# A change to a kernel

A Trainium2 kernel in raw Bass. Each change is traced through the code before it is run; then its result is given, and at the end why.

## The inputs

The reference program's inputs, by name, type and shape:

~~~text
L0_attn_x: float32 [4, 1024, 256]
L0_attn_Wqkvg: float32 [1024, 256]
L0_attn_bqkvg: float32 [1024]
L0_attn_wave_frequency: float32 [16]
L0_attn_wave_damping: float32 [16]
L0_attn_wave_phase: float32 [16]
L0_attn_field_coupling: float32 [16, 16]
L0_attn_Wout: float32 [256, 256]
L0_attn_bout: float32 [256]
L0_ffn_w_gate: float32 [704, 256]
L0_ffn_w_up: float32 [704, 256]
L0_ffn_w_down: float32 [256, 704]
L1_attn_w_qkv: float32 [256, 768]
L1_attn_w_out: float32 [256, 256]
L1_attn_b_out: float32 [256]
L1_ffn_Wr: float32 [256, 8]
L1_ffn_Wg: float32 [8, 256, 512]
L1_ffn_Wu: float32 [8, 256, 512]
L1_ffn_Wd: float32 [8, 512, 256]
L1_ffn_Sg: float32 [256, 512]
L1_ffn_Su: float32 [256, 512]
L1_ffn_Sd: float32 [512, 256]
~~~

## The kernel

This version passes the check below. Parts that the changes do not touch are left out, as marked.

~~~python
import concourse.bass as bass
from concourse import mybir
from contextlib import ExitStack
F32 = mybir.dt.float32
F32R = mybir.dt.float32r
BF16, F16 = mybir.dt.bfloat16, mybir.dt.float16
U32, U16 = mybir.dt.uint32, mybir.dt.uint16
ALU = mybir.AluOpType
ACT = mybir.ActivationFunctionType
AX = mybir.AxisListType
P = 128
B, N, D = 4, 1024, 256
T = B * N
NT = T // P
TB = N // P
KD = D // P
NCH = T // 512
CH = 512
HEADS, G = 16, 512
HD = D // HEADS
LAST = G - 2
# ... lines 22 to 25 left out
C_ID, C_IOTA, C_CAUSAL, C_CHAN = 0, 128, 640, 896
C_HALF = 912
C_EPS = 920
C_TRI, C_ONE, C_DOWN = 928, 1056, 1184
C_TOKEN = 1192
C_END = 1224
FF = 704
FFP = 768
# ... lines 34 to 41 left out
GROUPS = ((DIRECT, 8),) + tuple((i, min(i + 4, NE)) for i in range(8, NE, 4))
STAGES = 6
PARTS = 2 * (2 * KD * EH + EH // P * D) // (2 * D)
SLOTS = 3
AHEAD = 2
RX = 6
ORDER = ((0, 1, 6, 7, 4, 5, 2, 3), (4, 5, 2, 3, 0, 1, 6, 7))
COLUMN = (0, 1, 6, 7, 2, 3, 4, 5)
FEATURE = ((1, 5, 3), (3, 5, 1))
NP = NT // 2
EARLY_AT = 76 * 1024
TOP = 133 * 1024
BLK = 16
BELOW_ONE = 1 - 2.0 ** -24
MAGIC = 1.0625 * 2.0 ** 22
XB, HB = 2 * D // BLK, 2 * FF // BLK
# ... lines 58 to 63 stand in the diff
    return c // 2 * 3 + h if isinstance(c, int) else (c - h) + (c - h) // 2 + h
def build(nc, cst, xT, x, wqkvgT, wave_cols, bias_cols, coupling_rows, woutT, bout, wgu_rows, wd_rows, wqk_T, wo_rows, bo, wr, experts, out):
    ctx = ExitStack()
    with ctx:
# ... lines 68 to 72 left out
            t = nc.alloc_sbuf_tensor_at(name, shape, dt, offset=base + place["at"])
# ... lines 74 to 76 left out
        def sem(name):
            return ctx.enter_context(nc.semaphore(name))
        arena = ctx.enter_context(nc.sbuf_tensor("arena", [P, 206 * 1024 // 4], F32))
        base = nc.sbuf_base - 206 * 1024
        PS = ctx.enter_context(nc.psum_tensor("PS", [P, 8, 512], F32))
        X = sb("X", [P, NT, D])
        C = sb("C", [P, C_END])
        ident = C[:, C_ID:C_ID + P]
        st6 = sb("st6", [P, 8, 6])
        mv = sb("mv", [P, 8, 2])
# ... lines 87 to 95 left out
        xraw = sb("xraw", [P, 2, KD, CH])
        xh, xl = sb("xh", [P, 2, KD, CH], F32R), sb("xl", [P, 2, KD, CH], F32R)
        eq, rq, eg, ek, rk = (sb(n, [P, 2, CH]) for n in ("eq", "rq", "eg", "ek", "rk"))
        qf, kf = sb("qf", [P, 2, CH]), sb("kf", [P, 2, CH])
        features_end = place["at"]
        MC = sb("MC", [P, KD, D])
        we = [sb("we_0", [P, 2 * FFP])]
        QG = sb("QG", [P, KD, 2, N])
        DEP = sb("DEP", [P, KD, CH])
        dsum = sb("dsum", [P, KD, 2])
        cosA, sinA, cosB, sinB = (sb(n, [P, KD, CH]) for n in ("cosA", "sinA", "cosB", "sinB"))
        F1, F2, S1, S2 = (sb(n, [P, KD, CH]) for n in ("F1", "F2", "S1", "S2"))
        Y = sb("Y", [P, KD, CH])
        y_end = place["at"]
        wm, wes = sb("wm", [P, 2 * FFP], BF16), sb("wes", [P, 2, 2 * FFP // BLK])
        place["at"] = y_end + 4 * KD * CH
        gcol = sb("gcol", [P, KD])
        wave_at = place["at"] + 4 * KD * N
        Wv = sb("Wv", [P, 2, KD, N])
# ... lines 115 to 118 left out
        wc = sb("wc", [P, 3, KD])
        bc = sb("bc", [P, 8])
        nbc = sb("nbc", [P, 2])
        ob, obr = sb("ob", [2, D]), sb("obr", [2, 2, D], F32R)
        onr = sb("onr", [2, P], F32R)
        nmr = sb("nmr", [P, 8])
        sm = sb("sm", [P, 24, KD])
# ... lines 126 to 197 left out
        inner = [nc.alloc_sbuf_tensor_at(f"inner{c}", [P, 4, CH], F32, offset=base + place["at"] - 8 * 1024 * (3 - c)) for c in range(AHEAD)]
# ... lines 199 to 251 left out
        d_raw2 = sem("d_raw_on")
        xt_kept, d_lx, p_dev, high_part = (sem("d_" + n) for n in ("xt_kept", "lx", "p_dev", "high_part"))
        (ld_c, ld_wq, ld_wc, ld_x, ld_wo, ld_cp, ld_x0, ld_x1, s_out) = (
            sem(n) for n in ("ld_c", "ld_wq", "ld_wc", "ld_x", "ld_wo", "ld_cp", "ld_x0", "ld_x1", "s_out"))
        ld_xc = (ld_x0, ld_x1)
        (wq_hi, wq_lo, x_hi, x_lo, proj, act_q, dve_a, dve_v, act_s, dve_s, turns_done, pe_s) = (
            sem(n) for n in ("wq_hi", "wq_lo", "x_hi", "x_lo", "proj", "act_q", "dve_a", "dve_v",
                             "act_s", "dve_s", "turns_done", "pe_s"))
# ... lines 260 to 266 stand in the diff
            hi, lo = ((WGh[:, g], WGl[:, g]) if g < 4 else
                      (WD[:, 3 * (g - 4):3 * (g - 3)].rearrange("p a c -> p (a c)"), None))
# ... lines 269 to 276 left out
        def _(sp):
            sp.dma_start(wraw[:], wqkvgT).then_inc(ld_wq, 16)
            for h in range(2):
# ... lines 280 to 289 stand in the diff
                    sp.dma_start(xraw[:, h], xT[:, :, bass.ds((2 * b + h) * CH, CH)]).then_inc(ld_xc[h], 16)
            sp.wait_ge(proj, 8 * 2 * B)
            sp.dma_start(wrow[:], wd_rows).then_inc(ld_b2, 16)
            sp.wait_ge(ln_done, B)
            sp.dma_start(cw[:, 0:2], wqk_T).then_inc(c_ld, 16)
            sp.dma_start(cw[:, 2], wo_rows).then_inc(c_ld, 16)
            sp.dma_start(ob2[:], bo.partition_broadcast(P)).then_inc(c_ld, 16)
            sp.wait_ge(b_ln, NP)
            sp.dma_start(shared_raw[:], experts[E]).then_inc(d_raw, 16)
# ... lines 299 to 332 left out
        def _(act):
# ... lines 334 to 346 left out
            act.wait_ge(dve_s, 1)
            for m in range(KD):
                act.activation(cpe[:, m], cpl[:, m], ACT.Exp, bias=cs[:, 0, m:m + 1], accum_out=cs[:, 1, m:m + 1]).then_inc(act_s, 1)
            act.wait_ge(ld_wc, 32)
            act.activation(sm[:, 0], wc[:, 1], ACT.Abs)
            act.drain()
            act.activation(sm[:, 1], sm[:, 0], ACT.Exp, scale=-1.0)
# ... lines 354 to 407 stand in the diff
                    if i % 3 == 0:
                        act.drain()
                    act.activation(deviant[:, i % 3], X[:, b * TB + i], ACT.Copy, scale=1.0 / D, accum_out=mv[:, i, 0:1])
                act.drain()
                act.activation(rstd[:], mv[:, :, 0], ACT.Copy, scale=-(D ** -0.5))
                act.drain()
            def variances(b):
                for i in range(TB):
                    if i % 3 == 0:
                        act.drain()
                    last_ = act.activation(deviant[:, i % 3], X[:, b * TB + i], ACT.Square, scale=D ** -0.5, bias=rstd[:, i:i + 1], accum_out=mv[:, i, 1:2])
                last_.then_inc(mv_done, 1)
            def attention_normalise(b):
                act.wait_ge(rs_done, b + 1)
                for i in range(TB):
                    last_ = act.activation(X[:, b * TB + i], X[:, b * TB + i], ACT.Identity, scale=rstd[:, i:i + 1], bias=nmr[:, i:i + 1])
                last_.then_inc(ln_done, 1)
# ... lines 425 to 444 left out
            def weights_high(g):
                act.wait_ge(wt, g + 1)
                act.activation(weights[g][0], weights[g][2], ACT.Copy).then_inc(wt_hi, 1)
            def x_size(u, par):
                act.wait_ge(xq_n, u + 1)
                act.activation(bm[:, par], bx[:, par], ACT.Abs, scale=MAGIC).then_inc(xq_m, 1)
            def h_size(v, par):
# ... lines 452 to 460 stand in the diff
            act.preload_act_table(ACT.Silu)
            weights_high(3)
            def x_high(u, par):
                act.wait_ge(xt, u + 1)
                wait(act, gu, 2 * (u - 1))
                act.activation(bxh[:, par].rearrange("p t k c -> p (t k c)"), PS[:, 4], ACT.Copy).then_inc(xt_hi, 1)
# ... lines 467 to 475 left out
            def normalise(v, par):
                act.wait_ge(b_rs, v + 1)
                for i in range(2):
                    last_ = act.activation(X[:, 2 * v + i], X[:, 2 * v + i], ACT.Identity, scale=brs[:, par, i:i + 1], bias=bnm[:, par, i:i + 1])
                last_.then_inc(b_ln, 1)
            def step(u, par):
# ... lines 482 to 491 left out
                if live(u, 1, NP + 1):
# ... lines 493 to 498 stand in the diff
            attention_normalise(1)
# ... lines 500 to 512 stand in the diff
            step(NP - 2, 0)
            step(NP - 1, 1)
            act.wait_ge(c_ld, 48)
            act.activation(cwh[:].rearrange("p a k c -> p (a k c)"), cw[:].rearrange("p a k c -> p (a k c)"), ACT.Copy).then_inc(c_whi, 1)
            def fold_high():
                for j in range(2):
                    act.wait_ge(c_wp, j + 1)
                    act.activation(QKh[:, j].rearrange("p k c -> p (k c)"), PS[:, 2 + j], ACT.Copy, scale=(SCALE, 1.0)[j]).then_inc(c_whi, 1)
# ... lines 521 to 544 left out
            def normalise_chunk(c, h):
                act.wait_ge(c_rs, c + 1)
                for i in range(4):
                    last_ = act.activation(X[:, 4 * c + i], X[:, 4 * c + i], ACT.Identity, scale=crs[:, h, i:i + 1], bias=cnm[:, h, i:i + 1])
# ... lines 549 to 693 left out
        def _(pool):
# ... lines 695 to 704 left out
            def inverse_deviation(b):
                pool.wait_ge(mv_done, b + 1)
                wait(pool, ln_done, b)
                pool.tensor_tensor(rstd[:], mv[:, :, 1], C[:, C_EPS:C_EPS + TB], ALU.add)
                pool.tensor_tensor(nmr[:], zrow[:, 0:TB], mv[:, :, 0], ALU.subtract)
                pool.drain()
                pool.tensor_tensor(rstd[:], rstd[:], C[:, C_HALF:C_HALF + TB], ALU.pow)
                pool.drain()
                pool.tensor_tensor(nmr[:], nmr[:], rstd[:], ALU.mult).then_inc(rs_done, 1)
            with pool.Fori(1, B - 1) as b:
                inverse_deviation(b - 1)
            def dequantise(dst, x_, s_, n, done):
                pool.tensor_tensor(dst.rearrange("p (b e) -> p b e", e=BLK), x_.rearrange("p (b e) -> p b e", e=BLK),
                                   s_.unsqueeze(2).to_broadcast([P, n // BLK, BLK]), ALU.mult).then_inc(done, 1)
            def x_grid(u, par):
                pool.wait_ge(xq_a, u + 1)
# ... lines 721 to 727 stand in the diff
                wait(pool, ht, 2 * v - 2)
                for i in range(2):
                    half = slice(i * FF, (i + 1) * FF)
# ... lines 731 to 741 left out
            def step(u, par):
                if live(u, -1, NP - 2):
                    x_grid(u + 2, par)
                if live(u, 3, NP + 3):
                    deviation(u - 3, 1 - par)
# ... lines 747 to 759 stand in the diff
            for u in range(NP - 2, NP + 1):
                step(u, u % 2)
            pool.wait_ge(c_ld, 48)
            def add_bias(c, h):
                pool.wait_ge(c_xt, c + 1)
                rows = X[:, bass.ds(4 * c, 4)]
                pool.tensor_tensor(rows, rows, ob2[:, :].unsqueeze(1).to_broadcast([P, 4, D]), ALU.add).then_inc(c_bias, 1)
# ... lines 767 to 800 left out
            def split_part(e, n):
                place_, half, cols = (e + 2) % SLOTS, n % 2, slice(n // 2 * 2 * D, (n // 2 + 1) * 2 * D)
# ... lines 803 to 805 left out
                else:
                    pool.wait_ge(high_part, PARTS // 2 * (e - 2) + n // 2 + 1)
                    last_ = pool.tensor_tensor(lo, raw, hi.bitcast(F32), ALU.subtract)
# ... lines 809 to 813 left out
            def keep(g):
                first, end = GROUPS[g]
# ... lines 816 to 870 left out
            def deviation4(n, first, end, strips=slice(0, 4), done=d_rs):
                chunks, width = slice(first, end), strips.stop - strips.start
                eps, half = (C[:, at:at + width].unsqueeze(1).to_broadcast([P, end - first, width]) for at in (C_EPS, C_HALF))
# ... lines 874 to 896 left out
        def _(dve):
# ... lines 898 to 925 left out
            dve.tensor_scalar(S1[:], F1[:], ROUND, ROUND, ALU.add, ALU.subtract)
            dve.drain()
# ... lines 928 to 954 stand in the diff
                    dve.scalar_tensor_tensor(qf[:, m], eq[:, m], 1.0, rq[:, m], ALU.min, ALU.add).then_inc(dve_a, 1)
            def keys(c):
# ... lines 957 to 1019 stand in the diff
                dve.drain()
                dve.reciprocal(sm[:, 12], sm[:, 12])
# ... lines 1022 to 1060 stand in the diff
                dve.tensor_tensor(dsum[:, :, 0:1], dsum[:, :, 0:1], DEP[:, :, G - 1:G], ALU.add)
                for S in (S1, S2):
                    dve.tensor_tensor(S[:, :, spare], S[:, :, before], sm[:, 18].unsqueeze(2), ALU.mult)
# ... lines 1064 to 1072 left out
                dve.tensor_tensor(F1[:, :, last], S1[:, :, last], cosB[:, :, last], ALU.mult)
                dve.tensor_tensor(F2[:, :, last], S2[:, :, last], sinB[:, :, last], ALU.mult)
                dve.drain()
# ... lines 1076 to 1090 stand in the diff
                dve.wait_ge(ld_x, 16)
                for i in range(first, end):
# ... lines 1093 to 1107 stand in the diff
                dve.tensor_reduce(s_, blocks(src), AX.X, ALU.max, apply_absolute_value=True)
            def scales(s_, inv):
# ... lines 1110 to 1117 left out
            def to_grid(x_, m_, done):
                dve.scalar_tensor_tensor(x_, m_, MAGIC, x_, ALU.max, ALU.add)
                dve.drain()
                dve.scalar_tensor_tensor(x_, m_, MAGIC, x_, ALU.max, ALU.subtract).then_inc(done, 1)
# ... lines 1122 to 1134 left out
            def h_scaled(v, par):
                over_scale(hx[:, par], hv[:].rearrange("p i c -> p (i c)"), qinv[:, XB:], q_scaled)
# ... lines 1137 to 1181 stand in the diff
            dve.wait_ge(ln_done, 1)
# ... lines 1183 to 1190 stand in the diff
            weights_low(3)
            def x_low(u, par):
                dve.wait_ge(xt_hi, u + 1)
                dve.tensor_tensor(bxl[:, par].rearrange("p t k c -> p (t k c)"), PS[:, 4],
                                  bxh[:, par].rearrange("p t k c -> p (t k c)").bitcast(F32), ALU.subtract).then_inc(xt_lo, 1)
            def residual(v):
                wait(dve, b_rs, v - 1)
                dve.wait_ge(down, 2 * v + 2)
                rows = X[:, bass.ds(2 * v, 2)]
                dve.tensor_tensor(rows, PS[:, 7].rearrange("p (t d) -> p t d", d=D), rows, ALU.add).then_inc(b_sum, 1)
            def statistics(v, par):
# ... lines 1202 to 1205 left out
                for i in range(2):
                    last_ = dve.bn_aggr(bmv[:, par, i], st6[:, i])
                last_.then_inc(b_mv, 1)
# ... lines 1209 to 1212 left out
            def step(u, par, weights=False):
                has_x, has_h = live(u, -1, NP - 2), live(u, 1, NP + 1)
# ... lines 1215 to 1220 stand in the diff
                    part = slice(0 if has_x else XB, XB + HB if has_h else XB)
                    scales(qsc[:, par, part], qinv[:, part])
                if has_x:
                    x_scaled(u + 2, par)
                if has_h:
                    h_scaled(u - 1, 1 - par)
# ... lines 1227 to 1233 stand in the diff
                    to_grid(wq1[:], wq2[:], q_grid)
                if live(u, 3, NP + 3):
                    residual(u - 3)
# ... lines 1237 to 1245 left out
            dve.wait_ge(ld_b2, 16)
            largest(wsc[:], wrow[:])
# ... lines 1248 to 1260 stand in the diff
            step(NP - 1, 1)
            dve.wait_ge(c_whi, 1)
            dve.tensor_tensor(cwl[:].rearrange("p a k c -> p (a k c)"), cw[:].rearrange("p a k c -> p (a k c)"),
                              cwh[:].rearrange("p a k c -> p (a k c)").bitcast(F32), ALU.subtract).then_inc(c_wlo, 1)
            def fold_low():
                for j in range(2):
                    dve.wait_ge(c_whi, j + 2)
                    dve.scalar_tensor_tensor(QKl[:, j].rearrange("p k c -> p (k c)"), PS[:, 2 + j], (SCALE, 1.0)[j],
                                             QKh[:, j].rearrange("p k c -> p (k c)").bitcast(F32), ALU.mult, ALU.subtract).then_inc(c_wlo, 1)
            step_pair = step
            def x_low(c, h):
                dve.wait_ge(c_xhi, halves(c, h) + 1)
                dve.tensor_tensor(XTl[:, h, :, P:], PS[:, 0:2], XTh[:, h, :, P:].bitcast(F32), ALU.subtract).then_inc(c_xlo, 1)
                if h == 1:
                    dve.tensor_copy(XTl[:, 1, :, 0:P], XTl[:, 0, :, CH:].bitcast(F32)).then_inc(c_xlo, 1)
# ... lines 1276 to 1307 left out
            def statistics_chunk(c, h):
# ... lines 1309 to 1311 left out
                for i in range(4):
                    last_ = dve.bn_aggr(cmv[:, h, i], st6[:, i])
# ... lines 1314 to 1347 left out
            def x_low(n, h, rows):
                dve.wait_ge(d_xhi, n + 1)
                dve.tensor_tensor(DTl[:, h], rows, DTh[:, h].bitcast(F32), ALU.subtract).then_inc(d_xlo, 1)
# ... lines 1351 to 1493 left out
            def gated(c, part):
                if part == 0:
                    dve.wait_ge(d_gr[c], 16 * (8 if c < NCH - 1 else 4))
                dve.drain()
                for t in range(2 * (part % 2), 2 * (part % 2) + 2):
                    at = 4 * c + t
                    dve.scalar_tensor_tensor(X[:, at], gathered[c][:, part // 2, t], gate[:, part // 2, at:at + 1], X[:, at], ALU.mult, ALU.add)
# ... lines 1501 to 1586 left out
            dve.tensor_scalar(X[:, at], X[:, at], rstd4[:, last, 3:4], nmr4[:, last, 3:4], ALU.mult, ALU.add).then_inc(d_last, 1)
        @block.tensor
        def _(pe):
            def three(out_, wh, wl, vh, vl, first, last_):
# ... lines 1591 to 1600 stand in the diff
                        wait(pe, (act_q, act_g, act_k)[j // 2], KD * (c - 1) + j % 2 + 1)
# ... lines 1602 to 1623 stand in the diff
                    mm.then_inc(proj, 1)
            def couple(b, c, first=0, end=CH):
                pe.wait_ge(mix_scaled, KD)
                for m in range(KD):
                    pe.wait_ge(act_q, KD * c + m + 1)
                    for k in range(KD):
                        mm = pe.matmul(PS[:, m, first:end], MC[:, k, m * P:(m + 1) * P], Y[:, k, first:end], start=k == 0, stop=k == KD - 1)
                    mm.then_inc(coup, 1)
# ... lines 1632 to 1648 left out
            for k in range(KD):
                pe.wait_ge(act_q, k + 1)
                for m in range(KD):
                    t = pe.transpose(PS[:, k, m * P:(m + 1) * P], QG[:, m, 1, CH + k * P:CH + (k + 1) * P], ident)
                t.then_inc(pe_s, 1)
# ... lines 1654 to 1662 stand in the diff
                    out_project(b - 1)
            def weights_transpose(g):
# ... lines 1665 to 1668 left out
                for j in range(6):
                    if g < 4:
                        src = we[g // 2][:, j * D + (g % 2) * P:j * D + (g % 2 + 1) * P]
                    else:
                        i = 3 * (g - 4) + j // 2
# ... lines 1674 to 1680 stand in the diff
            out_project(B - 2, 0, TB // 2)
# ... lines 1682 to 1689 stand in the diff
            out_bias(2 * B - 1)
            out_project(B - 1, 0, TB // 2 - 1)
            pe.wait_ge(w_tail, KD * B)
            out_project(B - 1, TB // 2 - 1, TB // 2)
# ... lines 1694 to 1700 stand in the diff
                wait(pe, xt_lo, u)
# ... lines 1702 to 1729 left out
            def step(u, par):
                if live(u, 0, NP):
                    gate_up(u, par, 0)
                if live(u, -1, NP - 1):
                    x_transpose(u + 1)
                if live(u, 3, NP + 3):
                    down_(u - 3, 1)
                if live(u, 2, NP + 2):
                    h_transpose(u - 2, par, 0)
                if live(u, 0, NP):
                    gate_up(u, par, 1)
                if live(u, 2, NP + 2):
                    down_(u - 2, 0)
                    h_transpose(u - 2, par, 1)
# ... lines 1744 to 1775 left out
            def queries(c, h):
                pe.wait_ge(c_xlo, halves(c, h) + 1)
                wait(pe, c_res, 4 * (c - 1))
                if c == 0:
                    pe.wait_ge(c_wlo, 3)
                for m in range(KD):
                    for k in range(KD):
                        mm = three(PS[:, 2 + m], QKh[:, 0, k, m * P:(m + 1) * P], QKl[:, 0, k, m * P:(m + 1) * P],
                                   XTh[:, h, k, P:], XTl[:, h, k, P:], k == 0, k == KD - 1)
                mm.then_inc(c_y, 1)
            def values(c, h):
                if not isinstance(c, int) or c + 1 < NCH:
                    pe.wait_ge(c_xlo, halves(c + 1, 1 - h) + 1)
                for w in range(4):
                    for k in range(KD):
                        at = slice(P + w * P, 2 * P + w * P)
                        mm = three(PS[:, w // 2, (w % 2) * D:(w % 2 + 1) * D], XTh[:, h, k, at], XTl[:, h, k, at],
                                   QKh[:, 1, k], QKl[:, 1, k], k == 0, k == KD - 1)
                mm.then_inc(c_z, 1)
# ... lines 1795 to 1825 left out
            def step(c, h):
                if live(c, 0, NCH):
                    if c == 0:
                        pe.wait_ge(c_bias, 1)
                    scores(c, h)
                if live(c, -2, NCH - 2):
                    x_transpose(c + 2, h)
                if live(c, -1, NCH - 1):
                    queries(c + 1, 1 - h)
                if live(c, 0, NCH):
                    p_transpose(c)
                if live(c, -1, NCH - 1):
                    values(c + 1, 1 - h)
                if live(c, 0, NCH):
                    outputs(c, h)
# ... lines 1841 to 2045 left out
        xT=by_channel(x.T),
# ... lines 2047 to 2076 left out
~~~

## The check

Each version is built for the chip and then run in the instruction-level simulator with its race detector on. The run must end, and the outputs must be finite and agree with the reference within bounds. A version can fail by a data race, a semaphore race, a deadlock, NaN or inf, wrong values, a read of memory that it has not written, or a refusal by the build. The simulator fills memory that was never written with NaN and refuses most reads of bytes that still belong to an earlier tile.

## Change 1, to the kernel above

~~~diff
--- before.py
+++ after.py
@@ -58,6 +58,10 @@
 def wait(eng, sem, n):
     if not isinstance(n, int) or n > 0:
         eng.wait_ge(sem, n)
+def order(c):
+    return (0, 1, 4, 5, 2, 3, 6, 7) if c == 2 else ORDER[c % 2]
+def coupled(b):
+    return 2 * (b + (b > 0))
 def live(u, first, end):
     return not isinstance(u, int) or first <= u < end
 def halves(c, h):
@@ -260,7 +264,6 @@
         (mix_set, kernel_set, mix_scaled, y_sum, coup, wave0, w_tail, oproj, ob_rows, ln_sum, ln_done) = (
             sem(n) for n in ("mix_set", "kernel_set", "mix_scaled", "y_sum", "coup", "wave0", "w_tail",
                              "oproj", "ob_rows", "ln_sum", "ln_done"))
-        dve_r = sem("dve_r")
         mv_done, rs_done, act_g, act_k = sem("mv_done"), sem("rs_done"), sem("act_g"), sem("act_k")
         weights = []
         for g in range(6):
@@ -280,10 +283,16 @@
                 sp.dma_start(xraw[:, h], xT[:, :, h * CH:(h + 1) * CH]).then_inc(ld_xc[h], 16)
             sp.dma_start(woraw[:], woutT).then_inc(ld_wo, 16)
             sp.dma_start(ob[:], bout.partition_broadcast(2)).then_inc(ld_wo, 16)
+            sp.wait_ge(x_hi, 1)
+            sp.wait_ge(x_lo, 1)
+            sp.dma_start(xraw[:, 0], xT[:, :, 2 * CH:3 * CH]).then_inc(ld_xc[0], 16)
             sp.dma_start(X[:], x).then_inc(ld_x, 16)
+            sp.wait_ge(x_hi, 2)
+            sp.wait_ge(x_lo, 2)
+            sp.dma_start(xraw[:, 1], xT[:, :, 3 * CH:4 * CH]).then_inc(ld_xc[1], 16)
             sp.dma_start(we[0][:], wgu_rows[:, 0]).then_inc(ld_b, 16)
             sp.dma_start(we[1][:], wgu_rows[:, 1]).then_inc(ld_b, 16)
-            with sp.Fori(1, B) as b:
+            with sp.Fori(2, B) as b:
                 for h in range(2):
                     sp.wait_ge(x_hi, 2 * b + h - 1)
                     sp.wait_ge(x_lo, 2 * b + h - 1)
@@ -354,54 +363,56 @@
             act.activation(sm[:, 2], wc[:, 1], ACT.Exp)
             act.drain()
             act.activation(sm[:, 3], sm[:, 1], ACT.Ln, bias=1.0).then_inc(act_s, 1)
-            def features(b, h, rectify=True):
-                c = 2 * b + h
-                for j in ORDER[h]:
-                    if j >= 6:
-                        continue
-                    m = j % 2
-                    act.wait_ge(proj, 8 * c + ORDER[h].index(j) + 1)
-                    wait(act, dve_a, 6 * (c - 1) + FEATURE[1 - h][j // 2] + m)
-                    ps = PS[:, j]
-                    if j < 2:
-                        exp_ = act.activation(eq[:, m], ps, ACT.Exp, bias=bc[:, j:j + 1])
-                        if rectify:
-                            act.activation(rq[:, m], ps, ACT.Relu, bias=bc[:, j:j + 1]).then_inc(act_q, 1)
-                        else:
-                            exp_.then_inc(act_q, 1)
-                    elif j < 4:
-                        act.activation(eg[:, m], ps, ACT.Tanh, bias=nbc[:, m:m + 1], scale=0.5).then_inc(act_g, 1)
-                    else:
-                        exp_ = act.activation(ek[:, m], ps, ACT.Exp, bias=bc[:, j - 2:j - 1])
-                        if rectify:
-                            act.activation(rk[:, m], ps, ACT.Relu, bias=bc[:, j - 2:j - 1]).then_inc(act_k, 1)
-                        else:
-                            exp_.then_inc(act_k, 1)
-                if not isinstance(b, int) or b < B - 1:
+            def feature(c, j):
+                m = j % 2
+                act.wait_ge(proj, 8 * c + order(c).index(j) + 1)
+                wait(act, dve_a, 6 * (c - 1) + FEATURE[1 - c % 2][j // 2] + m)
+                ps = PS[:, j]
+                if j < 2:
+                    act.activation(eq[:, m], ps, ACT.Exp, bias=bc[:, j:j + 1])
+                    act.activation(rq[:, m], ps, ACT.Relu, bias=bc[:, j:j + 1]).then_inc(act_q, 1)
+                elif j < 4:
+                    act.activation(eg[:, m], ps, ACT.Tanh, bias=nbc[:, m:m + 1], scale=0.5).then_inc(act_g, 1)
+                else:
+                    act.activation(ek[:, m], ps, ACT.Exp, bias=bc[:, j - 2:j - 1])
+                    act.activation(rk[:, m], ps, ACT.Relu, bias=bc[:, j - 2:j - 1]).then_inc(act_k, 1)
+            def next_high(b, h):
+                if b < B - 1:
                     act.wait_ge(ld_xc[h], 16 * (b + 2))
-                    act.wait_ge(proj, 8 * (c + 1))
+                    act.wait_ge(proj, 8 * (2 * b + h + 1))
                     act.activation(xh[:, h], xraw[:, h], ACT.Copy).then_inc(x_hi, 1)
+            def features(b, h):
+                for j in order(2 * b + h):
+                    if j < 6:
+                        feature(2 * b + h, j)
+                next_high(b, h)
             features(0, 0)
             for k in range(KD):
                 act.wait_ge(pe_s, k + 1)
                 act.activation(MC[:, k], PS[:, k, 0:D], ACT.Copy).then_inc(act_s, 1)
-            act.wait_ge(dve_s, 3)
-            for m in range(KD):
-                act.activation(Wv[:, 0, m, 0:CH], C[:, C_IOTA:C_IOTA + CH], ACT.Exp, scale=sm[:, 8, m:m + 1]).then_inc(act_s, 1)
             for i, (cos_, sin_, turns) in enumerate(TABLES):
                 act.wait_ge(turns_done, i + 1)
                 for m in range(KD):
                     act.activation(sin_[:, m], turns[:, m], ACT.Sin, bias=sm[:, 15, m:m + 1], scale=-TWO_PI).then_inc(act_s, 1)
                 for m in range(KD):
                     act.activation(cos_[:, m], cos_[:, m], ACT.Sin, bias=sm[:, 14, m:m + 1], scale=-TWO_PI).then_inc(act_s, 1)
-            features(0, 1, rectify=False)
+            for j in (0, 1, 4, 5):
+                feature(1, j)
+            act.wait_ge(dve_s, 3)
+            for m in range(KD):
+                act.activation(Wv[:, 0, m, 0:CH], C[:, C_IOTA:C_IOTA + CH], ACT.Exp, scale=sm[:, 8, m:m + 1]).then_inc(act_s, 1)
+            for j in (2, 3):
+                feature(1, j)
             act.wait_ge(kernel_set, KD)
             for m in range(KD):
                 act.activation(Wv[:, 0, m, CH:], Wv[:, 0, m, 0:CH], ACT.Abs, accum_out=sm[:, 12, m:m + 1]).then_inc(act_s, 1)
+            next_high(0, 1)
             def wave(b, par):
+                ahead = b == 0 or b == B - 1
+                first = LAST if ahead else LAST + 1
                 for m in range(KD):
-                    act.wait_ge(wave0, KD * b + m + 1)
-                    act.activation(Wv[:, par, m, LAST + 1:], QG[:, m, par, LAST + 1:], ACT.Copy, scale=gcol[:, m:m + 1]).then_inc(w_tail, 1)
+                    act.wait_ge(wave0, coupled(b) + KD * ahead + m + 1)
+                    act.activation(Wv[:, par, m, first:], QG[:, m, par, first:], ACT.Copy, scale=gcol[:, m:m + 1]).then_inc(w_tail, 1)
             def means(b):
                 act.wait_ge(ln_sum, TB // 2 * (b + 1))
                 for i in range(TB):
@@ -452,9 +463,7 @@
                 act.wait_ge(q_scaled, v + 4)
                 act.activation(hm[:, par], hx[:, par], ACT.Abs, scale=MAGIC).then_inc(q_sized, 1)
             weights_high(0)
-            for m in range(KD):
-                act.wait_ge(wave0, KD * B + m + 1)
-                act.activation(Wv[:, (B - 1) % 2, m, LAST:], QG[:, m, (B - 1) % 2, LAST:], ACT.Copy, scale=gcol[:, m:m + 1]).then_inc(w_tail, 1)
+            wave(B - 1, 1)
             weights_high(1)
             x_size(0, 0)
             weights_high(2)
@@ -493,6 +502,8 @@
                     h_size(u - 1, 1 - par)
                 if live(u, 2, NP + 2):
                     h_high(2 * u - 4, 0)
+                if isinstance(u, int) and (u == 0 or u == 2):
+                    means(2 + u // 2)
                 if live(u, 0, NP):
                     gate_up(2 * u + 1, 1)
             step(-1, 1)
@@ -500,13 +511,15 @@
             act.wait_ge(q_scaled, 3)
             act.activation(wq2[:], wq1[:], ACT.Abs, scale=MAGIC).then_inc(q_sized, 1)
             step(0, 0)
-            attention_normalise(2)
+            variances(2)
             step(1, 1)
             weights_high(4)
             weights_high(5)
+            attention_normalise(2)
+            step(2, 0)
+            variances(3)
+            step(3, 1)
             attention_normalise(3)
-            step(2, 0)
-            step(3, 1)
             with act.Fori(2, NP // 2 - 1) as r:
                 step(2 * r, 0)
                 step(2 * r + 1, 1)
@@ -721,7 +734,7 @@
                 wait(pool, xt, u)
                 dequantise(bq[:], bx[:, par], qsc[:, par, 0:XB], 2 * D, xq_b)
             x_grid(0, 0)
-            pool.wait_ge(y_sum, B + 1)
+            pool.wait_ge(y_sum, B + 2)
             pool.memset(hq[:, :, :, FF:], 0.0)
             def h_grid(v, par):
                 pool.wait_ge(q_grid, v + 4)
@@ -747,13 +760,14 @@
                 if live(u, 1, NP + 1):
                     h_grid(u - 1, 1 - par)
             step(-1, 1)
-            inverse_deviation(B - 2)
             step(0, 0)
             pool.wait_ge(q_grid, 3)
             dequantise(wrow[:], wq1[:], wsc[:], 2 * FFP, wq_b)
+            inverse_deviation(B - 2)
+            step(1, 1)
+            step(2, 0)
             inverse_deviation(B - 1)
-            for u in range(1, 4):
-                step(u, u % 2)
+            step(3, 1)
             with pool.Fori(2, NP // 2 - 1) as r:
                 step(2 * r, 0)
                 step(2 * r + 1, 1)
@@ -928,27 +942,37 @@
             dve.tensor_tensor(F1[:], F1[:], S1[:], ALU.subtract)
             dve.wait_ge(act_s, 2)
             dve.reciprocal(cs[:, 2], cs[:, 1]).then_inc(dve_s, 1)
+            dve.wait_ge(act_s, 3)
+            dve.tensor_scalar(sm[:, 9], sm[:, 1], 1.0, -1.0, ALU.add, ALU.add)
+            dve.tensor_scalar(sm[:, 18], sm[:, 2], 1.0, None, ALU.add)
+            dve.tensor_tensor(sm[:, 19], sm[:, 3], sm[:, 1], ALU.mult)
+            dve.tensor_scalar(sm[:, 22], wc[:, 1], 0.0, None, ALU.max)
             dve.drain()
             for m in range(KD):
                 dve.scalar_tensor_tensor(Wv[:, 0, m, 0:CH], iota, sm[:, 5, m:m + 1], F1[:, m], ALU.mult, ALU.add)
+            dve.tensor_scalar(sm[:, 10], sm[:, 9], 0.0, None, ALU.is_equal)
+            dve.reciprocal(sm[:, 18], sm[:, 18])
             dve.drain()
             dve.tensor_scalar(F2[:], Wv[:, 0, :, 0:CH], ROUND, None, ALU.add)
             for m in range(KD):
                 dve.tensor_scalar(S1[:, m], Wv[:, 0, m, 0:CH], sm[:, 17, m:m + 1], None, ALU.add)
+            dve.tensor_tensor(sm[:, 9], sm[:, 9], sm[:, 10], ALU.add)
+            dve.tensor_tensor(sm[:, 10], sm[:, 10], sm[:, 1], ALU.mult)
             dve.drain()
             dve.scalar_tensor_tensor(F2[:], F2[:], ROUND, Wv[:, 0, :, 0:CH], ALU.subtract, ALU.subtract)
             dve.tensor_scalar(S2[:], S1[:], ROUND, None, ALU.add)
+            dve.reciprocal(sm[:, 9], sm[:, 9])
+            dve.tensor_tensor(sm[:, 22], sm[:, 22], sm[:, 10], ALU.add)
             dve.drain()
             dve.scalar_tensor_tensor(S2[:], S2[:], ROUND, S1[:], ALU.subtract, ALU.subtract)
+            dve.tensor_tensor(sm[:, 19], sm[:, 19], sm[:, 9], ALU.mult)
             split_low(0, 1)
             dve.drain()
             for cos_, _, turns in TABLES:
                 dve.tensor_scalar(cos_[:].bitcast(U32), turns[:].bitcast(U32), 0x7FFFFFFF, None, ALU.bitwise_and).then_inc(turns_done, 1)
-            def rectified(j, r_, done, at):
-                for m in range(KD):
-                    dve.wait_ge(done, KD + m + 1)
-                    dve.tensor_scalar(r_[:, m], PS[:, j + m], bc[:, at + m:at + m + 1], 0.0, ALU.add, ALU.max).then_inc(dve_r, 1)
-                dve.drain()
+            dve.tensor_tensor(sm[:, 8], sm[:, 22], sm[:, 19], ALU.add)
+            dve.drain()
+            dve.tensor_scalar(sm[:, 8], sm[:, 8], -1.0, None, ALU.mult).then_inc(dve_s, 1)
             def queries(c):
                 for m in range(KD):
                     dve.wait_ge(act_q, KD * c + m + 1)
@@ -957,63 +981,34 @@
                 for m in range(KD):
                     dve.wait_ge(act_k, KD * c + m + 1)
                     dve.scalar_tensor_tensor(kf[:, m], ek[:, m], 1.0, rk[:, m], ALU.min, ALU.add).then_inc(dve_a, 1)
+            def gated(c, par):
+                tok = slice(c % 2 * CH, (c % 2 + 1) * CH)
+                dve.drain()
+                for m in range(KD):
+                    dve.wait_ge(act_g, KD * c + m + 1)
+                    dve.scalar_tensor_tensor(QG[:, m, par, tok], eg[:, m], 1.0, qf[:, m], ALU.add, ALU.mult).then_inc(dve_a, 1)
+            def values(c):
+                for m in range(KD):
+                    dve.wait_ge(proj, 8 * c + order(c).index(6 + m) + 1)
+                    if c % 2 == 0:
+                        dve.scalar_tensor_tensor(DEP[:, m], PS[:, 6 + m], bc[:, 4 + m:5 + m], kf[:, m],
+                                                 ALU.add, ALU.mult).then_inc(dve_v, 1)
+                    else:
+                        dve.scalar_tensor_tensor(kf[:, m], PS[:, 6 + m], bc[:, 4 + m:5 + m], kf[:, m],
+                                                 ALU.add, ALU.mult, accum_out=dsum[:, m, 0:1]).then_inc(dve_v, 1)
             def half(b, par, h):
                 c = 2 * b + h
-                tok = slice(h * CH, (h + 1) * CH)
                 if h == 0:
                     queries(c)
                     keys(c)
                 else:
                     keys(c)
                     queries(c)
-                dve.drain()
-                for m in range(KD):
-                    dve.wait_ge(act_g, KD * c + m + 1)
-                    dve.scalar_tensor_tensor(QG[:, m, par, tok], eg[:, m], 1.0, qf[:, m], ALU.add, ALU.mult).then_inc(dve_a, 1)
-                for m in range(KD):
-                    dve.wait_ge(proj, 8 * c + ORDER[h].index(6 + m) + 1)
-                    if h == 0:
-                        dve.scalar_tensor_tensor(DEP[:, m], PS[:, 6 + m], bc[:, 4 + m:5 + m], kf[:, m],
-                                                 ALU.add, ALU.mult).then_inc(dve_v, 1)
-                    else:
-                        dve.scalar_tensor_tensor(kf[:, m], PS[:, 6 + m], bc[:, 4 + m:5 + m], kf[:, m],
-                                                 ALU.add, ALU.mult, accum_out=dsum[:, m, 0:1]).then_inc(dve_v, 1)
-                dve.drain()
-            dve.wait_ge(act_s, 3)
-            dve.tensor_scalar(sm[:, 9], sm[:, 1], 1.0, -1.0, ALU.add, ALU.add)
-            dve.tensor_scalar(sm[:, 18], sm[:, 2], 1.0, None, ALU.add)
-            dve.tensor_tensor(sm[:, 19], sm[:, 3], sm[:, 1], ALU.mult)
-            dve.tensor_scalar(sm[:, 22], wc[:, 1], 0.0, None, ALU.max)
-            dve.drain()
-            dve.tensor_scalar(sm[:, 10], sm[:, 9], 0.0, None, ALU.is_equal)
-            dve.reciprocal(sm[:, 18], sm[:, 18])
-            dve.drain()
-            dve.tensor_tensor(sm[:, 9], sm[:, 9], sm[:, 10], ALU.add)
-            dve.tensor_tensor(sm[:, 10], sm[:, 10], sm[:, 1], ALU.mult)
-            dve.drain()
-            dve.reciprocal(sm[:, 9], sm[:, 9])
-            dve.tensor_tensor(sm[:, 22], sm[:, 22], sm[:, 10], ALU.add)
-            dve.drain()
-            dve.tensor_tensor(sm[:, 19], sm[:, 19], sm[:, 9], ALU.mult)
-            dve.drain()
-            dve.tensor_tensor(sm[:, 8], sm[:, 22], sm[:, 19], ALU.add)
-            dve.drain()
-            dve.tensor_scalar(sm[:, 8], sm[:, 8], -1.0, None, ALU.mult).then_inc(dve_s, 1)
+                gated(c, par)
+                values(c)
+                dve.drain()
             half(0, 0, 0)
             split_low(1, 0)
-            dve.wait_ge(ld_wo, 32)
-            dve.tensor_copy(onr[:], C[0:2, C_ONE:C_ONE + P])
-            dve.tensor_copy(obr[:, 1], ob[:])
-            dve.drain()
-            dve.tensor_tensor(obr[:, 0], ob[:], obr[:, 1].bitcast(F32), ALU.subtract)
-            dve.drain()
-            dve.tensor_copy(obr[0:1, 0], ob[0:1, :]).then_inc(ob_rows, 1)
-            rectified(4, rk, act_k, 2)
-            for m in range(KD):
-                dve.wait_ge(act_s, 14 + m)
-                dve.tensor_tensor(Wv[:, 0, m, 0:CH], Wv[:, 0, m, 0:CH], cosB[:, m], ALU.mult).then_inc(kernel_set, 1)
-            rectified(0, rq, act_q, 0)
-            half(0, 0, 1)
             def mix_scale():
                 dve.wait_ge(act_s, 17)
                 dve.tensor_scalar(sm[:, 12], sm[:, 12], 1e-8, None, ALU.max)
@@ -1022,39 +1017,28 @@
                 dve.drain()
                 for k in range(KD):
                     dve.tensor_scalar(MC[:, k], MC[:, k], sm[:, 12, k:k + 1], 0.5, ALU.mult, ALU.mult).then_inc(mix_scaled, 1)
-            def conv(b):
-                dve.drain()
-                dve.tensor_tensor(dsum[:, :, 0:1], dsum[:, :, 0:1], DEP[:, :, G - 1:G], ALU.add)
-                dve.drain()
-                dve.tensor_tensor(DEP[:, :, LAST:LAST + 1], DEP[:, :, LAST:LAST + 1], dsum[:, :, 0:1], ALU.add)
-                dve.drain()
+            def recurrences():
                 dve.tensor_tensor(F1[:], DEP[:], cosA[:], ALU.mult)
                 dve.tensor_tensor(F2[:], DEP[:], sinA[:], ALU.mult)
                 dve.drain()
                 for S, F in ((S1, F1), (S2, F2)):
                     for m in range(KD):
                         dve.tensor_tensor_scan(S[:, m], sm[:, 18, m:m + 1].to_broadcast([P, CH]), F[:, m], 0.0, ALU.mult, ALU.add)
-                if b == 0:
-                    mix_scale()
-                else:
-                    residual(b - 1)
+            def rotate():
                 dve.drain()
                 dve.tensor_tensor(F1[:], S1[:], cosB[:], ALU.mult)
                 dve.tensor_tensor(F2[:], S2[:], sinB[:], ALU.mult)
                 dve.drain()
                 dve.tensor_tensor(Y[:], F1[:], F2[:], ALU.add).then_inc(y_sum, 1)
-            def conv_ahead(b):
-                dve.tensor_tensor(F1[:], DEP[:], cosA[:], ALU.mult)
-                dve.tensor_tensor(F2[:], DEP[:], sinA[:], ALU.mult)
-                dve.drain()
-                for S, F in ((S1, F1), (S2, F2)):
-                    for m in range(KD):
-                        dve.tensor_tensor_scan(S[:, m], sm[:, 18, m:m + 1].to_broadcast([P, CH]), F[:, m], 0.0, ALU.mult, ALU.add)
-                dve.drain()
-                dve.tensor_tensor(F1[:], S1[:], cosB[:], ALU.mult)
-                dve.tensor_tensor(F2[:], S2[:], sinB[:], ALU.mult)
-                dve.drain()
-                dve.tensor_tensor(Y[:], F1[:], F2[:], ALU.add).then_inc(y_sum, 1)
+            def conv(b):
+                dve.drain()
+                dve.tensor_tensor(dsum[:, :, 0:1], dsum[:, :, 0:1], DEP[:, :, G - 1:G], ALU.add)
+                dve.drain()
+                dve.tensor_tensor(DEP[:, :, LAST:LAST + 1], DEP[:, :, LAST:LAST + 1], dsum[:, :, 0:1], ALU.add)
+                dve.drain()
+                recurrences()
+                residual(b - 1)
+                rotate()
             def conv_last_column():
                 last, before, spare = (slice(i, i + 1) for i in (LAST, LAST - 1, LAST + 1))
                 dve.drain()
@@ -1076,15 +1060,15 @@
                 dve.tensor_tensor(Y[:, :, last], F1[:, :, last], F2[:, :, last], ALU.add).then_inc(y_sum, 1)
             def wave_ahead(b, par):
                 for m in range(KD):
-                    dve.wait_ge(coup, KD * b + m + 1)
+                    dve.wait_ge(coup, coupled(b) + m + 1)
                     dve.tensor_tensor(Wv[:, par, m, 0:LAST], PS[:, m, 0:LAST], QG[:, m, par, 0:LAST], ALU.mult).then_inc(wave0, 1)
             def wave_last_column(b):
                 for m in range(KD):
-                    dve.wait_ge(coup, KD * (b + 1) + m + 1)
+                    dve.wait_ge(coup, coupled(b) + KD + m + 1)
                     dve.tensor_copy(gcol[:, m:m + 1], PS[:, m, LAST:LAST + 1]).then_inc(wave0, 1)
             def wave(b, par):
                 for m in range(KD):
-                    dve.wait_ge(coup, KD * b + m + 1)
+                    dve.wait_ge(coup, coupled(b) + m + 1)
                     dve.tensor_copy(gcol[:, m:m + 1], PS[:, m, LAST:LAST + 1])
                     dve.tensor_tensor(Wv[:, par, m, 0:LAST + 1], PS[:, m, 0:LAST + 1], QG[:, m, par, 0:LAST + 1], ALU.mult).then_inc(wave0, 1)
             def residual(b, first=0, end=TB // 2):
@@ -1093,15 +1077,6 @@
                     dve.wait_ge(oproj, TB * b + 2 * i + 2)
                     rows = X[:, bass.ds(b * TB + 2 * i, 2)]
                     dve.tensor_tensor(rows, PS[:, 2 + i].rearrange("p (t d) -> p t d", d=D), rows, ALU.add).then_inc(ln_sum, 1)
-            def attention_statistics(b):
-                dve.drain()
-                for i in range(TB):
-                    dve.bn_stats(st6[:, i], X[:, b * TB + i])
-                wait(dve, rs_done, b)
-                dve.drain()
-                for i in range(TB):
-                    last_ = dve.bn_aggr(mv[:, i], st6[:, i])
-                last_.then_inc(mv_done, 1)
             def blocks(v):
                 return v.rearrange("p (b e) -> p b e", e=BLK)
             def largest(s_, src):
@@ -1137,45 +1112,70 @@
             def h_to_grid(v, par):
                 dve.wait_ge(q_sized, v + 4)
                 to_grid(hx[:, par], hm[:, par], q_grid)
-            def early_scaled(g):
+            def early_largest(g):
                 dve.wait_ge(ld_b, 16 * (g + 1))
                 largest(wes[:, g], we[g][:])
+            def early_scaled(g):
                 scales(wes[:, g], wei[:])
                 over_scale(we[g][:], we[g][:], wei[:], q_scaled)
-            def early_to_grid(g):
-                dve.wait_ge(q_sized, g + 1)
-                to_grid(we[g][:], wm[:], q_grid)
+            def early_dequantised(g):
                 dve.drain()
                 dve.tensor_tensor(blocks(we[g][:]), blocks(we[g][:]), wes[:, g].unsqueeze(2).to_broadcast([P, 2 * FFP // BLK, BLK]),
                                   ALU.mult).then_inc(wq_b, 1)
             def weights_low(g):
                 dve.wait_ge(wt_hi, g + 1)
                 dve.tensor_tensor(weights[g][1], weights[g][2], weights[g][0].bitcast(F32), ALU.subtract).then_inc(wt_lo, 1)
-            conv(0)
+            dve.wait_ge(act_s, 9)
+            recurrences()
+            keys(1)
+            dve.drain()
+            values(1)
+            for m in range(KD):
+                dve.wait_ge(act_s, 14 + m)
+                dve.tensor_tensor(Wv[:, 0, m, 0:CH], Wv[:, 0, m, 0:CH], cosB[:, m], ALU.mult).then_inc(kernel_set, 1)
+            rotate()
+            queries(1)
+            gated(1, 0)
+            mix_scale()
+            conv_last_column()
             split_low(1, 1)
+            dve.wait_ge(ld_wo, 32)
+            dve.tensor_copy(onr[:], C[0:2, C_ONE:C_ONE + P])
+            dve.tensor_copy(obr[:, 1], ob[:])
+            dve.drain()
+            dve.tensor_tensor(obr[:, 0], ob[:], obr[:, 1].bitcast(F32), ALU.subtract)
+            dve.drain()
+            dve.tensor_copy(obr[0:1, 0], ob[0:1, :]).then_inc(ob_rows, 1)
             half(1, 1, 0)
+            wave_ahead(0, 0)
             split_low(2, 0)
-            wave(0, 0)
+            early_largest(0)
+            wave_last_column(0)
             early_scaled(0)
             half(1, 1, 1)
             conv(1)
             split_low(2, 1)
-            early_to_grid(0)
+            dve.wait_ge(q_sized, 1)
+            to_grid(we[0][:], wm[:], q_grid)
+            early_dequantised(0)
             half(2, 0, 0)
             split_low(3, 0)
             wave(1, 1)
+            early_largest(1)
             early_scaled(1)
             half(2, 0, 1)
             conv(2)
             split_low(3, 1)
-            early_to_grid(1)
             half(3, 1, 0)
             wave(2, 0)
-            conv_ahead(3)
+            recurrences()
+            rotate()
             half(3, 1, 1)
             conv_last_column()
             wave_ahead(3, 1)
             residual(2, 0, 2)
+            dve.wait_ge(q_sized, 2)
+            to_grid(we[1][:], wm[:], q_grid)
             weights_low(0)
             residual(2, 2, 4)
             wave_last_column(3)
@@ -1183,8 +1183,8 @@
             x_largest(0, 0)
             scales(qsc[:, 0, 0:XB], qinv[:, 0:XB])
             x_scaled(0, 0)
+            early_dequantised(1)
             weights_low(1)
-            attention_statistics(2)
             x_to_grid(0, 0)
             weights_low(2)
             residual(3)
@@ -1215,6 +1215,8 @@
                 if has_h:
                     dve.drain()
                     h_largest(u - 1, 1 - par)
+                if isinstance(u, int) and u == -1:
+                    x_low(0, 0)
                 if has_x:
                     x_largest(u + 2, par)
                 if has_x or has_h:
@@ -1227,7 +1229,7 @@
                 if live(u, 0, NP):
                     dve.drain()
                     hidden(2 * u, 0)
-                if live(u, -1, NP - 1):
+                if live(u, 0, NP - 1):
                     x_low(u + 1, 1 - par)
                 if weights:
                     dve.wait_ge(q_sized, 3)
@@ -1248,13 +1250,14 @@
             scales(wsc[:], winv[:])
             over_scale(wq1[:], wrow[:], winv[:], q_scaled)
             step(0, 0, weights=True)
-            attention_statistics(B - 1)
             step(1, 1)
-            dve.wait_ge(ln_done, B - 1)
+            dve.wait_ge(ln_done, 2)
             step(2, 0)
             step(3, 1)
+            step(4, 0)
+            step(5, 1)
             dve.wait_ge(ln_done, B)
-            with dve.Fori(2, NP // 2 - 1) as r:
+            with dve.Fori(3, NP // 2 - 1) as r:
                 step(2 * r, 0)
                 step(2 * r + 1, 1)
             step(NP - 2, 0)
@@ -1591,10 +1594,10 @@
                 pe.matmul(out_, wh, vh, start=first, stop=False)
                 pe.matmul(out_, wh, vl, start=False, stop=False)
                 return pe.matmul(out_, wl, vh, start=False, stop=last_)
-            def project(b, h):
+            def project(b, h, blocks=slice(0, 8)):
                 c = 2 * b + h
                 pe.wait_ge(x_hi, c + 1)
-                for j in ORDER[h]:
+                for j in order(c)[blocks]:
                     o = COLUMN[j]
                     cols = slice(o * P, (o + 1) * P)
                     if j < 6:
@@ -1602,22 +1605,19 @@
                     else:
                         wait(pe, dve_v, KD * (c - 1) + j - 5)
                     if h == 1 and j < 2:
-                        wait(pe, wave0, KD * (b - 1) + j + 1)
                         if b == 0:
                             pe.wait_ge(act_s, 4 + j)
-                    if c == 2 and j < 2:
-                        pe.wait_ge(dve_r, KD + j + 1)
-                    if c == 2 and 4 <= j < 6:
-                        pe.wait_ge(dve_r, j - 3)
+                        else:
+                            pe.wait_ge(wave0, coupled(b) - KD + j + 1)
                     if h == 0 and 2 <= j < 6:
                         wait(pe, ln_sum, TB // 2 * (b - 1))
                     for k in range(KD):
                         pe.matmul(PS[:, j], WQh[:, k, cols], xh[:, h, k], start=k == 0, stop=False)
                     for k in range(KD):
-                        if j == ORDER[0][0] and c == 0:
+                        if j == order(0)[0] and c == 0:
                             pe.wait_ge(wq_lo, k + 1)
                         pe.matmul(PS[:, j], WQl[:, k, cols], xh[:, h, k], start=False, stop=False)
-                    if j == ORDER[h][0]:
+                    if j == order(c)[0]:
                         pe.wait_ge(x_lo, c + 1)
                     for k in range(KD):
                         mm = pe.matmul(PS[:, j], WQh[:, k, cols], xl[:, h, k], start=False, stop=k == KD - 1)
@@ -1654,9 +1654,16 @@
             project(0, 1)
             for b in range(1, B):
                 project(b, 0)
-                pe.wait_ge(y_sum, b)
-                couple(b - 1, 2 * b)
-                project(b, 1)
+                pe.wait_ge(y_sum, b + (b > 1))
+                couple(b - 1, 2 * b, 0, LAST if b == 1 else CH)
+                if b == 1:
+                    project(1, 1, slice(0, 4))
+                    pe.wait_ge(y_sum, 2)
+                    pe.wait_ge(wave0, KD)
+                    couple(0, 2, LAST, CH)
+                    project(1, 1, slice(4, 8))
+                else:
+                    project(b, 1)
                 if b < B - 1:
                     out_bias(2 * b + 1)
                     pe.wait_ge(w_tail, KD * b)
@@ -1674,7 +1681,7 @@
                         src = wrow[:, (j % 2) * FFP + i * P:(j % 2) * FFP + (i + 1) * P]
                     t = pe.transpose(weights[g][2][:, j * P:(j + 1) * P], src, ident)
                 t.then_inc(wt, 1)
-            pe.wait_ge(y_sum, B)
+            pe.wait_ge(y_sum, B + 1)
             couple(B - 1, 2 * B - 1, 0, LAST)
             out_bias(2 * B - 1)
             pe.wait_ge(w_tail, KD * (B - 1))
@@ -1682,8 +1689,8 @@
             pe.wait_ge(dve_v, KD * 2 * B)
             weights_transpose(0)
             out_project(B - 2, TB // 2, TB)
-            pe.wait_ge(y_sum, B + 1)
-            pe.wait_ge(wave0, KD * B)
+            pe.wait_ge(y_sum, B + 2)
+            pe.wait_ge(wave0, coupled(B - 1) + KD)
             couple(B - 1, 2 * B - 1, LAST, CH)
             weights_transpose(1)
             pe.wait_ge(ln_sum, TB // 2 * (B - 1))
@@ -1694,7 +1701,7 @@
             weights_transpose(2)
             out_project(B - 1, TB // 2, TB)
             weights_transpose(3)
-            pe.wait_ge(wave0, KD * (B + 1))
+            pe.wait_ge(wave0, coupled(B - 1) + 2 * KD)
             pe.wait_ge(ln_sum, TB // 2 * B)
             def x_transpose(u):
                 pe.wait_ge(xq_b, u + 1)
~~~

### Trace

1. Hunks in order.
- Helpers `order(c)` (chunk 2 gets its own order) and `coupled(b)`.
- `dve_r` is dropped.
- SP: the chunk 2 and chunk 3 loads of `xraw` leave the loop, which becomes `Fori(2, B)`.
- ACT: `features` is split into `feature`/`next_high`. The table Sins now come before the `Wv` Exp and before chunk 1's features. `wave` covers the first and last batch with `coupled`. `means`/`variances` replace DVE statistics for batches 2 and 3.
- Pool: y_sum target `B + 2`, and `inverse_deviation` moved.
- DVE: the `sm` chain is interleaved with the turns; `rectified` is gone; `half` is split into `gated`/`values`; `conv_ahead` becomes `recurrences`/`rotate`; batch 0 is reordered to begin with `dve.wait_ge(act_s, 9)`; early weights are split; steps 4 and 5 are unrolled.
- PE: `order`, and batch 0's couple split at LAST, with new y_sum and wave0 targets.

2. SP loads. Chunk 2 into `xraw[:, 0]` waits x_hi 1 and x_lo 1, the last readers of chunk 0. Chunk 3 waits 2 and 2. The loop at b=2, h=0 waits 2*2+0-1 = 3, so chunk 4 follows chunk 2's readers. ld_xc[0] reaches 16*(b+2) = 32 for `next_high(0, 0)`, which is the new chunk 2 load. Counts agree.

3. dve_a and FEATURE. Chunk 0 counts queries 1-2, keys 3-4, gated 5-6, matching (1, 5, 3). Chunk 1 now runs keys(1), then queries(1), then gated(1, 0): 1-2, 3-4, 5-6, matching (3, 5, 1). Chunk 2 goes through `half` with h=0. No mismatch.

4. Chunk 1 features on ACT run 0, 1, 4, 5, then 2, 3, while PE produces 4, 5, 2, 3, 0, 1, 6, 7. `feature(1, 0)` waits proj 8+4+1 = 13. PE needs act_k 1 for j=4, act_g 1 for j=2, and act_s 4 for j=0. All come from chunk 0's features and the MC copies, issued earlier on ACT. There is no cycle.

5. act_s numbers. cpe Exp gives 1-2, Ln 3, MC copies 4-5. Formerly `Wv` Exp took 6-7 and the tables took 8 and up. The old kernel step waited 14+m before reading cosB, and mix_scale waited 17 after the two Abs instructions. Hence two tables of four activations each, 8-15, with cosB's cos at 14-15: table A is first and table B second. Now the tables are 6-13 (sinA 6-7, cosA 8-9, sinB 10-11, cosB 12-13), `Wv` Exp 14-15, Abs 16-17. `kernel_set` at 14+m covers both `Wv` and cosB. mix_scale's 17 still holds.

6. The `sm` chain. `sm[:, 8]` is formed after waiting act_s 3. Each dependent pair has a drain between: 9 to 10 to 9 to reciprocal to 19 to 8. `dve_s` rises to 2 on sm 8 after cs gave 1. ACT's `wait_ge(dve_s, 3)` was unchanged in meaning, since the same increments remain in printed and unprinted lines; the third is not printed, but the set of increments did not change.

7. `dve.wait_ge(act_s, 9)` then `recurrences()`. Its reads are DEP, cosA, sinA and sm 18; cosA and sinA are complete at 9. Its writes are F1, F2, S1 and S2. Question: who still reads those? ACT's `act.activation(sin_[:, m], turns[:, m], ACT.Sin, ...)` reads the turns buffer of each table. DVE forms the wrapped turns in exactly two places: `F2 = ... subtract Wv` and `S2 = ... subtract S1`. Immediately afterwards it takes their absolute values into cos_ for the two tables. The TABLES line is left out, but these are the only two printed wrapped values, and S2's value has no other printed reader. So one of F2 and S2 is table B's turns, read by the Sins numbered 10 and 11.

8. Does any other wait order those reads before the writes? Before `recurrences`, DVE runs half(0, 0, 0), which waits act_q, act_k and act_g for chunk 0, and `split_low(1, 0)`. The chunk 0 ACT work precedes all the tables, and `next_high(0, 0)` also precedes them. The next ACT wait on DVE after 9 is keys(1), on act_k 3, issued after the scans. PE signals (proj, pe_s) cannot carry news of Sins 10-11, since nothing on PE before that waits for them. So the writes
`dve.tensor_tensor(F2[:], DEP[:], sinA[:], ALU.mult)` and
`tensor_tensor_scan(S[:, m], ...)` into S2 are unordered with ACT's table B Sins.

9. Does the timing save it? If the turns are S2, the scans come after two 1024-element multiplies, so the Sins will probably be over and the values right. If they are F2, the overwrite is much nearer. Either way no semaphore or queue stands between; the engines synchronise only through semaphores, as the Trainium skill's overview states. The old order hid this: the full tables preceded `kernel_set`'s wait at 14+m, ahead of conv(0). A happens-before detector reports it whichever buffer it is.

10. Remaining counts. coup: batch 0 gives 4 (two calls), then 6, 8, 10, 12. coupled(0..3) = 0, 4, 6, 8, consistent with `coupled(b)+m+1`. wave0: 4, 6, 8, 10, 12; PE waits 10 and 12 at the end. y_sum: 1, 2, 3, 4, 5, 6; PE waits b=1:1, 2, b=2:3, b=3:4, then 5 and 6; Pool 6. These close.

11. The batch 0 split. `couple(0, 2, LAST, CH)` waits wave0 2, so PS banks 0-1 have been read by `wave_ahead(0, 0)`. Then `project(1, 1, slice(4, 8))` waits wave0 coupled(1)-2+j+1 = 3 and 4, the gcol copies. `conv_last_column` runs before half(1, 1, 0) overwrites DEP. ACT's `wave(0, ...)` waits 0+2+m+1 = 3. No gap.

12. The removed `dve_r` waits guarded DVE reads of PSUM in `rectified`. Those reads are gone, and ACT's Relu now carries act_q and act_k, which PE already waits on.

13. Weighing. The semaphore counts hold and no cycle appears. The one fault is the wait on act_s 9, which covers table A's results but not table B's reads of F2 or S2 before DVE rewrites both. It exists on every schedule as a missing order, and wrong values would appear only with unlucky timing. The forecast is a data race in batch 0. The remaining doubt is the unprinted TABLES line, which might name some other buffer.

Verdict before the run: it fails with a data race (chance of passing: 15 in 100).

### Result

The version failed with a data race.

~~~text
RaceCondition: Single-core race (core 0)
WRITE(S2_79) without proper synchronization with prior op READ(S2_79) which is Activation instruction #32, but this WRITE is only synchronized with Activation instructions through #31.
Prior Instruction I-420 : ACT Activation wait:S[turns_done]>=2 out=[dt.float32@sinB_75_set:[[1024, 128], [1, 512]]] in=[dt.float32@S2_79_set:[[1024, 128], [1, 512]], dt.float32@sm_94_set+30:[[48, 128], [1, 1]], -6.283185, 0] func=ActivationFunctionType.Sin  update:S[act_s]++1
Current Instruction I-2804 : DVE TensorScalarPtr out=[dt.float32@S2_79_set:[[1024, 128], [1, 512]]] in=[dt.float32@sm_94_set+36:[[48, 128], [0, 512]], 0, dt.float32@F2_77_set:[[1024, 128], [1, 512]]] op0=AluOpType.mult reverse0=False op1=AluOpType.add reverse1=False apply_transpose=False is_tensor_scalar_addr=False is_scalar_tensor_tensor=True is_tensor_tensor_scan=True negate_second_output=False 
~~~

## Trying a fix

Steps 7 and 8 found it. The message settles the buffer: I-420 is table B's first Sin, `act_s` 10, reading S2; I-2804 is the S2 scan in `recurrences()`. `dve.wait_ge(act_s, 9)` stops two Sins short; at 11 it covers the reads of both S2 halves.

~~~diff
--- before.py
+++ after.py
@@ -1126,5 +1126,5 @@
                 dve.wait_ge(wt_hi, g + 1)
                 dve.tensor_tensor(weights[g][1], weights[g][2], weights[g][0].bitcast(F32), ALU.subtract).then_inc(wt_lo, 1)
-            dve.wait_ge(act_s, 9)
+            dve.wait_ge(act_s, 11)
             recurrences()
             keys(1)
~~~

Count 11 covers both Sins that read S2, and the earlier table A Sins with them. ACT reaches it once `turns_done` is 2, and the Sins wait for nothing that DVE issues later, so no cycle arises. `rotate()` still follows the waits for 14 and 15. The remaining risk is a fault hidden later, chiefly in the reordered statistics or the early `x_low(0, 0)`, whose ACT partner is partly left out. Chance of passing: 83 in 100.

The patched version passed the check.

The run confirms that raising the wait from 9 to 11 closes the fault and that no second one shows; the patched version was not run on a chip. It cures the race with more order than needed: the `F1` and `F2` multiplies and the `S1` scans now also wait for Sins 10 and 11, giving up that overlap. The wait for 11 could stand directly before the `S2` scans in `recurrences()`, for batch 0 alone, with the wait for 9 kept ahead of the multiplies.

## Why change 1 failed

The Trainium skill's overview gives the rule: engines run independently and synchronise only through semaphores. In the passing kernel the sinB Sins held 12-13, and DVE waited 14+m before the `kernel_set` multiply, ahead of `conv(0)`, so both reads were over. A chip has the same unordered overwrite in the failing version; the multiplies and the `S1` scans come first, so a wrong value is not certain.

The trace in hindsight. Steps 7 and 8 decided it, and step 5's recount agrees with the message.

In step 9, "hid" is a loose word for the old order, which closed the hazard; the wait that the step names there is the right one.

Steps 7 and 13 left open whether `F2` or `S2` fed table B, since TABLES is left out. Step 8 listed the `F2` multiply as a racing write as well. The message settles it: `S2`. `F2` is then likely table A, read by Sins 6-7, which wait 9 already covered.

Step 6 is false in "`dve_s` rises to 2 on sm 8 after cs gave 1". ACT waits `dve_s` 1 before the `cpe` Exps that give `act_s` 1-2, and DVE waits `act_s` 2 before the `cs` reciprocal, so the unprinted increment must come first. The reciprocal then gives 2, and sm 8 gives the 3 that ACT awaits. The step's conclusion about that wait holds.

To carry over. When work is moved ahead of a counted wait on another engine, recount what that number covers for every buffer the work overwrites, not only for the tables it reads. Here 9 covered cosA and sinA but not the sinB reads of `S2`.
